# A change to a kernel

A Trainium2 kernel in Tile. Each change is traced through the code before it is run; then its result is given, and at the end why.

## The inputs

The reference program's inputs, by name, type and shape:

~~~text
x: float32 [384, 1024]
src: int32 [6528]
dst: int32 [6528]
edge_type_5: int32 [6528]
L0_gnn_edge_type_weights: float32 [4]
L0_gnn_wq: float32 [1024, 1024]
L0_gnn_bq: float32 [1024]
L0_gnn_wk: float32 [1024, 1024]
L0_gnn_bk: float32 [1024]
L0_gnn_wv: float32 [1024, 1024]
L0_gnn_bv: float32 [1024]
L0_gnn_wiq: float32 [1024, 1024]
L0_gnn_biq: float32 [1024]
L0_gnn_wik: float32 [1024, 1024]
L0_gnn_bik: float32 [1024]
L0_gnn_wiv: float32 [1024, 1024]
L0_gnn_biv: float32 [1024]
L0_gnn_wo: float32 [1024, 1024]
L0_gnn_bo: float32 [1024]
L0_ffn_clip_x: float32 [1]
L0_ffn_clip_down: float32 [1]
L0_ffn_w_gate: float32 [352, 1024]
L0_ffn_w_up: float32 [352, 1024]
L0_ffn_w_down: float32 [1024, 352]
~~~

## The kernel

This version passes the check below. Parts that the changes do not touch are left out, as marked.

~~~python
from contextlib import ExitStack
from itertools import chain, islice
import concourse.bass as bass
import concourse.tile as tile
from concourse import mybir
from concourse._compat import with_exitstack
from concourse.masks import make_identity
F32 = mybir.dt.float32
BF16 = mybir.dt.bfloat16
I32 = mybir.dt.int32
I8 = mybir.dt.int8
AF = mybir.ActivationFunctionType
ALU = mybir.AluOpType
AX = mybir.AxisListType
PSUM = bass.MemoryType.PSUM
P = 128
N = 384
NT = N // P
F = 1024
KC = F // P
E = 6528
EC = E // P
GROUP = 4
FIRST = 2
HN = N // 2
HK = KC // 2
WARM = 36
LATE = 4
ON_VECTOR = 384
H = 16
D = F // H
I = 352
ICS = [(0, 128), (128, 128), (256, 96)]
EPS = 1e-5
QMAX = 127.0
SCALE = 0.125
NO_EDGE = -8e30
def row_bcast(ap, n):
    return bass.AP(tensor=ap.tensor, offset=ap.offset, ap=[[0, P], [1, n]])
@with_exitstack
def gnn_ffn_kernel(ctx: ExitStack, tc: tile.TileContext, a: dict, out: bass.AP):
    nc = tc.nc
    const = ctx.enter_context(tc.tile_pool(name="const", bufs=1))
    small = ctx.enter_context(tc.tile_pool(name="small", bufs=2))
    act = ctx.enter_context(tc.tile_pool(name="act", bufs=5))
    w = ctx.enter_context(tc.tile_pool(name="w", bufs=8))
    ffn = ctx.enter_context(tc.tile_pool(name="ffn", bufs=1))
    rows_p = ctx.enter_context(tc.tile_pool(name="rows", bufs=3))
    ps_mm = ctx.enter_context(tc.tile_pool(name="ps_mm", bufs=2, space=PSUM))
    ps_tp = ctx.enter_context(tc.tile_pool(name="ps_tp", bufs=2, space=PSUM))
    ctx.enter_context(tc.manual_schedule(engines={mybir.EngineType.PE, mybir.EngineType.SP, mybir.EngineType.Pool}))
    def load_w(name, j):
        wt = w.tile([P, F], F32, name="wt")
        nc.sync.dma_start(wt, a[name][j])
        return wt
    x = act.tile([P, NT, F], F32, name="actT")
    for t in range(NT):
        if t == NT - 1:
            wq_first = [load_w("wq", o) for o in range(FIRST)]
        nc.sync.dma_start(x[:, t, :], a["x"][t * P : (t + 1) * P, :])
    bias_rows = const.tile([6 * KC, P], F32)
    etw = const.tile([P, 4], F32)
    clip = const.tile([P, 2], F32)
    ident = const.tile([P, P], F32)
    make_identity(nc, ident)
    turned = ctx.enter_context(tc.tile_pool(name="turned", bufs=1))
    ph1_stack = ExitStack()
    ph1 = ph1_stack.enter_context(tc.tile_pool(name="ph1", bufs=2))
    edges_i = ph1.tile([EC, 3, P], I32, name="edges_i", bufs=1)
    nc.gpsimd.dma_start(bias_rows[: 5 * KC], a["biases"])
    nc.gpsimd.dma_start(bias_rows[5 * KC :], a["L0_gnn_biv"].rearrange("(c p) -> c p", p=P))
    nc.gpsimd.dma_start(etw, row_bcast(a["L0_gnn_edge_type_weights"], 4))
    nc.gpsimd.dma_start(clip[:, 0:1], row_bcast(a["L0_ffn_clip_x"], 1))
    nc.gpsimd.dma_start(clip[:, 1:2], row_bcast(a["L0_ffn_clip_down"], 1))
    for j, name in enumerate(("src", "dst", "edge_type_5")):
        nc.gpsimd.dma_start(edges_i[:, j, :], a[name].rearrange("(c p) -> c p", p=P))
    ahead = ph1.tile([P, GROUP * P], F32, name="ahead", bufs=1)
    nc.gpsimd.iota(ahead, pattern=[[1, GROUP * P]], base=0, channel_multiplier=-1, allow_small_or_imprecise_dtypes=True)
    nowhere = const.tile([P, EC], F32)
    nc.gpsimd.iota(nowhere, pattern=[[P, EC]], base=1 << 20, channel_multiplier=1, allow_small_or_imprecise_dtypes=True)
    quarter_eps = const.tile([P, 1], F32)
    nc.vector.memset(quarter_eps, 0.25 * EPS)
    def rstd_of(rstd, var, name, beside=None):
        u = small.tile([P, 1], F32, name=f"u{name}")
        nc.scalar.activation(u, var, AF.Sqrt, bias=quarter_eps, scale=0.25)
        quarter = small.tile([P, 1], F32, name=f"quarter{name}")
        nc.vector.tensor_scalar(quarter, var, 0.25, 0.25 * EPS, op0=ALU.mult, op1=ALU.add)
        if beside:
            beside()
        r0 = small.tile([P, 1], F32, name=f"r{name}")
        nc.vector.reciprocal(r0, u)
        s1 = small.tile([P, 1], F32, name=f"s{name}")
        nc.vector.scalar_tensor_tensor(s1, r0, quarter, u, op0=ALU.mult, op1=ALU.add)
        nc.vector.reciprocal(rstd, s1)
    def all_max(col, ps_tile, factor=None):
        nc.tensor.transpose(ps_tile, col.to_broadcast([P, P]), ident)
        m = small.tile([P, 1], F32, name="allmax")
        if factor is None:
            nc.vector.tensor_reduce(m, ps_tile, axis=AX.X, op=ALU.max)
        else:
            scaled = small.tile([P, P], F32, name="allscaled", bufs=1)
            nc.vector.tensor_tensor_reduce(
                scaled, ps_tile, factor.to_broadcast([P, P]), 1.0, 0.0, op0=ALU.mult, op1=ALU.max, accum_out=m
            )
        return m
    w_scale = ffn.tile([P, 2, 3], F32)
    wd_scale = ffn.tile([P, KC], F32)
    nc.gpsimd.memset(w_scale, 0.0)
    mask = ffn.tile([P, NT, N], F32)
    sig = ffn.tile([P, 2], F32)
    per_max = ffn.tile([P, 5], F32)
    ident_b = const.tile([P, P], BF16)
    later = ph1.tile([P, GROUP * P], F32, name="later", bufs=1)
    bias = const.tile([P, 6 * KC], F32)
    w8 = const.tile([P, 4], F32)
    def right_sums(src, pool, name, in_place=True):
        b11, b21, b12, b22 = src[:, :HK, :HN], src[:, HK:, :HN], src[:, :HK, HN:], src[:, HK:, HN:]
        new = pool.tile([P, 3 if in_place else 4, HK, HN], F32, name=name, bufs=1)
        t2, t3, t4 = (new[:, j] for j in range(3))
        t1 = b12 if in_place else new[:, 3]
        def steps():
            for o, i0, i1 in ((t3, b22, b12), (t1, b12, b11), (t2, b22, t1), (t4, b21, t2)):
                for k in range(0, HK, 2):
                    nc.vector.tensor_sub(o[:, k : k + 2], i0[:, k : k + 2], i1[:, k : k + 2])
                    yield
        return (b11, b21, b22, t1, t2, t3, t4), steps()
    def left_sums(wa, wb, pool):
        half = HK * P
        s1 = pool.tile([P, half], F32, name="s1")
        s2 = pool.tile([P, half], F32, name="s2")
        def steps():
            nc.vector.tensor_add(s1, wb[:, :half], wb[:, half:])
            yield
            nc.vector.tensor_sub(s2, s1, wa[:, :half])
            yield
            nc.vector.tensor_sub(wb[:, :half], wa[:, :half], wb[:, :half])
            yield
        return (s1, s2), steps()
    freed = []
    def project2(wa, wb, sums, right, da, db, bias_a, bias_b, pool, name, aside=None):
        half = HK * P
# ... lines 142 to 144 left out
        def product(left, r):
            z = pool.tile([P, HN], F32, name=name)
            for k in range(HK):
                nc.tensor.matmul(
                    z, left[:, k * P : (k + 1) * P], r[:, k, :], start=(k == 0), stop=(k == HK - 1)
                )
                yield
            return z
        def other():
            if aside:
                aside()
        def add(dst, z, b, with_):
            nc.vector.scalar_tensor_tensor(dst, z, b, with_, op0=ALU.add, op1=ALU.add)
        z = yield from product(wa[:, :half], b11)
        nc.scalar.copy(a1, z)
        other()
        z = yield from product(s2, t2)
        freed.append(nc.vector.tensor_add(b1, z, a1).ins)
        other()
        z = yield from product(wa[:, half:], b21)
        add(a1, z, bias_a, a1)
        nc.vector.tensor_sub(wa[:, half:], wa[:, half:], s2)
        other()
        z = yield from product(s1, t1)
        nc.scalar.activation(b2, z, AF.Identity, bias=bias_b)
        add(a2, z, bias_a, b1)
        other()
        z = yield from product(wb[:, :half], t3)
# ... lines 173 to 178 left out
        z = yield from product(wb[:, half:], t4)
        add(b1, z, bias_b, b1)
        other()
        yield
    def in_turn(*steps):
        steps = list(steps)
        while steps:
            for s in list(steps):
                try:
                    yield next(s)
                except StopIteration:
                    steps.remove(s)
    def run(steps):
        for _ in steps:
            pass
    xnT = act.tile([P, KC, N], F32, name="actT")
    qT = act.tile([P, KC, N], F32, name="actT")
    kT = act.tile([P, KC, N], F32, name="actT")
    vT = act.tile([P, KC, N], F32, name="actT")
    with ph1_stack:
        key_row_d = tc.dram_tile([1, E], F32, name="key_row_d")
        mask_d = tc.dram_tile([N * N, 1], F32, name="mask_d")
        key_row = ph1.tile([EC, P], F32, name="key_row", bufs=1)
        key_b = []
        def load_keys():
            c0 = len(key_b) * 4 * GROUP
            part = ph1.tile([P, 4 * GROUP * P], F32, name="key_b", bufs=3)
            n = min(4 * GROUP, EC - c0) * P
            nc.gpsimd.dma_start(part[:, :n], row_bcast(key_row_d[:, c0 * P : c0 * P + n], n))
            key_b.append(part)
        ed = const.tile([P, 3, EC], F32)
        key = const.tile([P, EC], F32)
        value = const.tile([P, EC], F32)
        edges_f = ph1.tile([EC, 3, P], F32, name="edges_f", bufs=1)
        ps_p = ph1_stack.enter_context(tc.tile_pool(name="ps_p", bufs=4, space=PSUM))
# ... lines 214 to 216 left out
        root = small.tile([P, 1], F32, name="root")
        nc.vector.memset(root, 1.0)
        nc.scalar.activation(root, root, AF.Sqrt)
        mv1 = small.tile([P, NT, 2], F32, name="mv1")
        rstd1 = small.tile([P, NT], F32, name="rstd1")
        pm_first = [ps_mm.tile([P, N], F32, name="mm") for _ in range(FIRST)]
        def row_stats(t):
            st = small.tile([P, 2, 6], F32, name="st")
            for j in range(2):
                nc.vector.bn_stats(st[:, j, :], x[:, t, j * 512 : (j + 1) * 512])
            nc.vector.bn_aggr(mv1[:, t, :], st.rearrange("p a b -> p (a b)"))
            rstd_of(rstd1[:, t : t + 1], mv1[:, t, 1:2], "1")
        def normalise(t):
            xn = rows_p.tile([P, F], F32, name="row")
            for j in range(2):
                hs = slice(j * 512, (j + 1) * 512)
                nc.vector.tensor_scalar(
                    xn[:, hs], x[:, t, hs], mv1[:, t, 0:1], rstd1[:, t : t + 1], op0=ALU.subtract, op1=ALU.mult
                )
            return xn
        def turn(t, xn, g):
            pt = ps_tp.tile([P, 4, P], F32, name="tp")
            for j in range(4):
                c = 4 * g + j
                nc.tensor.transpose(pt[:, j, :], xn[:, c * P : (c + 1) * P], ident)
            for j in range(0, 4, 2):
                c = 4 * g + j
                nc.scalar.copy(xnT[:, c : c + 2, t * P : (t + 1) * P], pt[:, j : j + 2, :])
        def q_first(o, t, ks=range(KC)):
            ts = slice(t * P, (t + 1) * P)
            for k in ks:
                nc.tensor.matmul(
                    pm_first[o][:, ts], wq_first[o][:, k * P : (k + 1) * P], xnT[:, k, ts],
                    start=(k == 0), stop=(k == KC - 1),
                )
        pt = ps_tp.tile([P, P], F32, name="tp")
        for _ in range(WARM):
            nc.tensor.transpose(pt, ident, ident)
        row_stats(0)
        xn = normalise(0)
# ... lines 257 to 267 left out
        nc.vector.scalar_tensor_tensor(
            key_row, edges_f[:, 0, :], float(N), edges_f[:, 1, :], op0=ALU.mult, op1=ALU.add
        )
        nc.gpsimd.dma_start(key_row_d.rearrange("a (c p) -> (a c) p", p=P), key_row)
        for _ in range(3):
            load_keys()
        nc.gpsimd.memset(mask, NO_EDGE)
        xn = normalise(2)
        q_first(0, 1)
        q_first(1, 1, range(6))
        turn(2, xn, 0)
        q_first(1, 1, range(6, KC))
        turn(2, xn, 1)
        wneg = small.tile([P, 4], F32, name="wneg")
        nc.vector.tensor_scalar(wneg, etw, -1.0, None, op0=ALU.mult)
        wnab = small.tile([P, 4], F32, name="wnab")
        nc.vector.tensor_tensor(wnab, wneg, etw, op=ALU.min)
        wexp = small.tile([P, 4], F32, name="wexp")
        nc.scalar.activation(wexp, wnab, AF.Exp)
        wln = small.tile([P, 4], F32, name="wln")
        nc.scalar.activation(wln, wexp, AF.Ln, bias=1.0)
        pt = ps_tp.tile([P, 512], F32, name="tp")
        nc.tensor.transpose(pt[:, : 6 * KC], bias_rows, ident[: 6 * KC, : 6 * KC])
        wq_next = [load_w("wq", o) for o in (2, 3)]
        sums_next, steps = left_sums(*wq_next, ph1)
        run(steps)
        nc.vector.tensor_copy(bias, pt[:, : 6 * KC])
        x_right, steps = right_sums(xnT, ph1, "x_right", in_place=False)
        run(steps)
        q_first(0, 2)
        nc.scalar.activation(qT[:, 0, :], pm_first[0], AF.Identity, bias=bias[:, 0:1])
        pt = ps_tp.tile([P, 3, EC], F32, name="tp")
        for j in range(3):
            nc.tensor.transpose(pt[:, j, :], edges_f[:, j, :], ident[:EC, :EC])
        nc.vector.tensor_copy(ed, pt)
        q_first(1, 2)
        nc.scalar.activation(qT[:, 1, :], pm_first[1], AF.Identity, bias=bias[:, 1:2])
        nc.vector.scalar_tensor_tensor(key, ed[:, 0, :], float(N), ed[:, 1, :], op0=ALU.mult, op1=ALU.add)
        def tables():
            wpos = small.tile([P, 4], F32, name="wpos")
            nc.vector.tensor_scalar(wpos, etw, 0.0, None, op0=ALU.max)
            nc.vector.tensor_copy(ident_b, ident)
            nc.vector.tensor_scalar(later, ahead, 0.0, None, op0=ALU.is_gt)
            yield
            ty = ph1.tile([P, EC], F32, name="ty", bufs=1)
            nc.vector.tensor_scalar(ty, ed[:, 2, :], -1.0, None, op0=ALU.add)
            wrap = ph1.tile([P, EC], F32, name="wrap", bufs=1)
            nc.vector.tensor_scalar(wrap, ty, 0.0, 4.0, op0=ALU.is_lt, op1=ALU.mult)
            yield
            ty1 = ph1.tile([P, EC], F32, name="ty1", bufs=1)
            nc.vector.tensor_add(ty1, ty, wrap)
            ty2 = ph1.tile([P, EC], F32, name="ty2", bufs=1)
            nc.vector.tensor_scalar(ty2, ty1, 0.0, 3.0, op0=ALU.max, op1=ALU.min)
            yield
            off = ph1.tile([P, P], F32, name="off", bufs=1)
            nc.vector.tensor_scalar(off, ident, 0.0, NO_EDGE, op0=ALU.is_equal, op1=ALU.mult)
            wsp = small.tile([P, 4], F32, name="wsp")
            nc.vector.tensor_add(wsp, wpos, wln)
            nc.vector.tensor_scalar(w8, wsp, 1.0 / SCALE, None, op0=ALU.mult)
            yield
            for t in range(NT):
                nc.vector.scalar_tensor_tensor(
                    mask[:, t, t * P : (t + 1) * P], ident, w8[:, 3:4], off, op0=ALU.mult, op1=ALU.add
                )
            yield
            nc.gpsimd.dma_start(mask_d.rearrange("(t p m) a -> p t (m a)", t=NT, p=P), mask)
            nc.vector.tensor_scalar(value, ty2, 0.0, w8[:, 0:1], op0=ALU.is_equal, op1=ALU.mult)
            for k in range(1, 4):
                vk = small.tile([P, EC], F32, name="vk")
# ... lines 337 to 339 left out
        dup = const.tile([P, EC], F32)
        place = const.tile([P, EC], I32)
        def mask_groups():
            before = []
            landed = mybir.DependencyInfo(mybir.DependencyClass.Sync, mybir.DependencyReason.DATA)
            for c0 in range(0, EC, GROUP):
# ... lines 346 to 348 left out
                for c in range(c0, c0 + n):
                    left = (c0 + n - c) * P
                    junk = ph1.tile([P, GROUP * P], F32, name="junk")
# ... lines 352 to 357 left out
                kept = small.tile([P, n], F32, name="kept")
                nc.vector.scalar_tensor_tensor(kept, dup[:, cs], 0.0, key[:, cs], op0=ALU.is_equal, op1=ALU.mult)
                gone = small.tile([P, n], F32, name="gone")
# ... lines 361 to 363 left out
                for c in range(c0, c0 + n):
                    ins = nc.gpsimd.indirect_dma_start(
                        out=mask_d, out_offset=bass.IndirectOffsetOnAxis(ap=place[:, c : c + 1], axis=0),
                        in_=value[:, c : c + 1], in_offset=None, bounds_check=N * N - 1, oob_is_err=False,
                    )
                    for other in group:
                        tc.declare_no_dep(ins.ins, other.ins, reason="distinct places in the mask")
                    for other in before:
                        tc.add_manual_dep(ins.ins, other.ins.name, landed, reason="the last of equal edges wins")
                    group.append(ins)
                before = group
                if c0 + n - k0 == 4 * GROUP and len(key_b) * 4 * GROUP < EC:
                    load_keys()
                yield
            back = nc.gpsimd.dma_start(mask, mask_d.rearrange("(t p m) a -> p t (m a)", t=NT, p=P))
            for other in before:
                tc.add_manual_dep(back.ins, other.ins.name, landed, reason="the mask is whole")
        groups = mask_groups()
        def bias_of(b):
            return bias[:, b * KC : (b + 1) * KC]
        todo = [(name, o) for name in ("wq", "wk", "wv", "wiq") for o in range(0, KC, 2)][FIRST // 2 :]
        todo.append(("wik", 0))
        q2 = act.tile([P, KC, N], F32, name="actT")
        work = {
            name: (x_right, dst, bias_of(j)) for j, (name, dst) in enumerate((("wq", qT), ("wk", kT), ("wv", vT)))
        }
        for i, (name, o) in enumerate(todo[:-1]):
            (wa, wb), sums = wq_next, sums_next
            right, dst, cols = work[name]
            if name == "wq" and o == FIRST:
                aside = tables()
            elif name == "wiq" and o == KC - 2:
                aside = k_steps
            else:
                aside = islice(groups, GROUP + 1)
            wq_next = [load_w(todo[i + 1][0], todo[i + 1][1] + j) for j in range(2)]
            sums_next, steps = left_sums(*wq_next, turned if todo[i + 1][0] == "wik" else ph1)
            if name == "wv" and o == KC - 4:
                q_right, q_steps = right_sums(qT, ph1, "right")
                work["wiq"] = (q_right, q2, bias_of(3))
            if name == "wv" and o >= KC - 4:
                steps = in_turn(steps, islice(q_steps, 4))
            if name == "wiq" and o == KC - 4:
                k_right, k_steps = right_sums(kT, turned, "k_right")
                steps = in_turn(steps, islice(k_steps, 4))
            aside = in_turn(aside, steps)
            run(project2(
                wa, wb, sums, right, dst[:, o], dst[:, o + 1], cols[:, o : o + 1], cols[:, o + 1 : o + 2], ps_p, "p",
                lambda: next(aside, None),
            ))
            run(aside)
            if i == 0:
                nc.scalar.activation(sig, clip, AF.Sigmoid)
                nc.scalar.activation(per_max[:, 0:1], sig[:, 0:1], AF.Copy, scale=1.0 / QMAX)
                nc.scalar.activation(
                    per_max[:, 1:5], sig[:, 1:2].to_broadcast([P, 4]), AF.Copy, scale=1.0 / QMAX
                )
        run(groups)
    ffn_w = ctx.enter_context(tc.tile_pool(name="ffn_w", bufs=1))
    wgT = ffn_w.tile([P, KC, I], BF16)
    wuT = ffn_w.tile([P, KC, I], BF16)
    wdT = ffn_w.tile([P, 3, F], BF16)
    wd_late = ffn_w.tile([P, LATE, I], BF16)
    v2 = act.tile([P, NT, F], F32, name="actT")
    outT = act.tile([P, KC, N], F32, name="actT")
    def quantise_rows(wn, rows, n, scale, on_scalar=False, wq=None):
        mx = small.tile([P, 1], F32, name="wmx")
        nc.vector.tensor_reduce(mx[:rows], wn[:rows, :n], axis=AX.X, op=ALU.max, apply_absolute_value=True)
        nc.vector.tensor_scalar(scale, mx[:rows], 1.0 / QMAX, None, op0=ALU.mult)
        rs = small.tile([P, 1], F32, name="wrs")
        nc.vector.reciprocal(rs[:rows], scale)
        w8b = rows_p.tile([P, F], I8, name="w8b", bufs=1)
        nc.scalar.activation(w8b[:rows, :n], wn[:rows, :n], AF.Copy, scale=rs[:rows])
        if wq is None:
            wq = rows_p.tile([P, F], BF16, name="wqi", bufs=2)
        if on_scalar:
            nc.scalar.copy(wq[:rows, :n], w8b[:rows, :n])
        else:
            nc.vector.tensor_copy(wq[:rows, :n], w8b[:rows, :n])
        return wq
    units = [(name, m, ic) for m, name in enumerate(("L0_ffn_w_gate", "L0_ffn_w_up")) for ic in range(3)]
    units += [("L0_ffn_w_down", 2, c) for c in range(KC)]
    quantised = []
    def quantising():
        ahead = []
        def load_row():
            name, m, j = units[len(ahead)]
            i0, rows = ICS[j] if m < 2 else (j * P, P)
            wn = rows_p.tile([P, F], F32, name="row")
            nc.sync.dma_start(wn[:rows, : F if m < 2 else I], a[name][i0 : i0 + rows, :])
            ahead.append(wn)
# ... lines 455 to 457 left out
        for u, (name, m, j) in enumerate(units):
# ... lines 459 to 461 left out
            if m < 2:
                rows = ICS[j][1]
                quantised.append(quantise_rows(wn, rows, F, w_scale[:rows, m, j : j + 1], on_scalar=u < 3))
            else:
                late = wd_late[:, j - KC + LATE, :] if j >= KC - LATE else None
                quantised.append(quantise_rows(wn, P, I, wd_scale[:, j : j + 1], wq=late))
            yield
    def turning():
        for u, (_, m, j) in enumerate(units[: len(units) - LATE]):
            wq = quantised[u]
            if m < 2:
                i0, rows = ICS[j]
                pt = ps_tp.tile([P, KC, P], BF16, name="tp")
                for k in range(KC):
                    nc.tensor.transpose(pt[:, k, :rows], wq[:rows, k * P : (k + 1) * P], ident_b[:rows, :rows])
                nc.scalar.copy((wgT, wuT)[m][:, :, i0 : i0 + rows], pt[:, :, :rows])
            else:
                pt = ps_tp.tile([P, 3, P], BF16, name="tp")
                for ic, (i0, rows) in enumerate(ICS):
                    nc.tensor.transpose(pt[:rows, ic, :], wq[:, i0 : i0 + rows], ident_b)
                nc.scalar.copy(wdT[:, 0:2, j * P : (j + 1) * P], pt[:, 0:2, :])
                nc.scalar.copy(wdT[:96, 2, j * P : (j + 1) * P], pt[:96, 2, :])
            yield
    prep, turns = quantising(), turning()
    next(prep)
    with ExitStack() as ph:
        at = ph.enter_context(tc.tile_pool(name="at", bufs=4))
        pair_p = ph.enter_context(tc.tile_pool(name="pair", bufs=2))
        vs = ph.enter_context(tc.tile_pool(name="vs", bufs=1))
        ps_sc = ph.enter_context(tc.tile_pool(name="ps_sc", bufs=4, space=PSUM))
        def inner_k(p):
            k2 = pair_p.tile([P, 2, N], F32, name="k2")
            if p == 0:
                (wa, wb), sums = wq_next, sums_next
            else:
                wa, wb = (load_w("wik", p + j) for j in range(2))
                sums, steps = left_sums(wa, wb, turned)
                run(steps)
            b0 = 4 * KC + p
            return k2, project2(
                wa, wb, sums, k_right, k2[:, 0], k2[:, 1], bias[:, b0 : b0 + 1], bias[:, b0 + 1 : b0 + 2],
                ps_mm, "mm",
            )
        v_left = vs.tile([P, 3, HK, P], F32, name="v_left")
        def v_left_sums():
            a11, a12, a21, a22 = (vT[:, k0 : k0 + HK, t * P : (t + 1) * P] for t in range(2) for k0 in (0, HK))
            s1, s2, s4 = (v_left[:, j] for j in range(3))
            nc.vector.tensor_add(s1, a21, a22)
            nc.vector.tensor_sub(s2, s1, a11)
            nc.vector.tensor_sub(s4, a12, s2)
            nc.vector.tensor_sub(a21, a11, a21)
        def load_v(c):
            cs = slice(c * 256, (c + 1) * 256)
            wt = []
            for j in range(2):
                wt.append(w.tile([P, F], F32, name="wt"))
                nc.sync.dma_start(
                    wt[j].rearrange("p (k o) -> p k o", k=HK),
                    a["wiv"][j * HK : (j + 1) * HK, :, cs].rearrange("k p o -> p k o"),
                )
            return [x.rearrange("p (k o) -> p k o", k=HK) for x in wt]
        def v_right_sums(wt):
            b12, b21, b22 = wt[0][:, :, P:], wt[1][:, :, :P], wt[1][:, :, P:]
            new = vs.tile([P, 4, HK, P], F32, name="v_right")
            t1, t2, t3, t4 = (new[:, j] for j in range(4))
            nc.vector.tensor_sub(t1, b12, wt[0][:, :, :P])
            nc.vector.tensor_sub(t2, b22, t1)
            nc.vector.tensor_sub(t3, b22, b12)
            nc.vector.tensor_sub(t4, b21, t2)
            return t1, t2, t3, t4
        def inner_v(c, wt, sums=None):
            c0 = c * 256
            def plain(t):
                pm = ps_mm.tile([P, 256], F32, name="mm")
                for k in range(KC):
                    nc.tensor.matmul(
                        pm, vT[:, k, t * P : (t + 1) * P], wt[k // HK][:, k % HK, :],
                        start=(k == 0), stop=(k == KC - 1),
                    )
                    if k < KC - 1:
                        yield
                freed.append(nc.vector.tensor_copy(v2[:, t, c0 : c0 + 256], pm).ins)
                yield
            def seven():
# ... lines 546 to 552 left out
                def products(*factors):
                    z = ps_mm.tile([P, 2, P], F32, name="mm")
                    for j, (left, right) in enumerate(factors):
                        for k in range(HK):
                            nc.tensor.matmul(
                                z[:, j, :], left[:, k, :], right[:, k, :], start=(k == 0), stop=(k == HK - 1)
                            )
                            yield
                    return [z[:, j, :] for j in range(2)]
# ... lines 562 to 577 left out
            return chain(plain(NT - 1), seven())
        taken = []
        def scores(q2, k2):
            e = [at.tile([P, NT, N], F32, name="e") for _ in range(2)]
            mn = [small.tile([P, NT], F32, name=f"mn{h}") for h in range(2)]
            sm = [small.tile([P, NT], F32, name=f"sm{h}") for h in range(2)]
            for ts in ((0, 1), (2,)):
                ps = {(t, h): ps_sc.tile([P, N], F32, name="sc") for t in ts for h in range(2)}
                for t in ts:
                    for h in range(2):
                        hs = slice(h * D, (h + 1) * D)
                        nc.tensor.matmul(
                            ps[t, h], q2[hs, t * P : (t + 1) * P], k2[hs, :], start=True, stop=True
                        )
                for t in ts:
                    for h in range(2):
                        s = at.tile([P, N], F32, name="s")
                        taken.append(nc.vector.tensor_tensor_reduce(
                            s, ps[t, h], mask[:, t, :], -SCALE, 3.0e38, op0=ALU.add, op1=ALU.min,
                            accum_out=mn[h][:, t : t + 1],
                        ).ins)
                        nc.scalar.activation(
                            e[h][:, t, :], s, AF.Exp, bias=mn[h][:, t : t + 1], scale=-1.0,
                            accum_out=sm[h][:, t : t + 1],
                        )
                if t < NT - 1:
                    yield e
            for h in range(2):
                rs = small.tile([P, NT], F32, name=f"rs{h}")
                nc.vector.reciprocal(rs, sm[h])
                for t in range(NT):
                    nc.vector.tensor_scalar(e[h][:, t, :], e[h][:, t, :], rs[:, t : t + 1], None, op0=ALU.mult)
            yield e
        def weigh(p, e):
            eT = [[None] * NT for _ in range(2)]
            for m in range(NT):
                for h in range(2):
                    pt = ps_tp.tile([P, N], F32, name="tp")
                    for t in range(NT):
                        nc.tensor.transpose(pt[:, t * P : (t + 1) * P], e[h][:, t, m * P : (m + 1) * P], ident)
                    eT[h][m] = at.tile([P, N], F32, name="eTs", bufs=6)
                    nc.scalar.copy(eT[h][m], pt)
                yield
            pav = ps_sc.tile([P, N], F32, name="sc")
            for m in range(NT):
                for h in range(2):
                    c0 = (2 * p + h) * D
                    nc.tensor.matmul(
                        pav[h * D : (h + 1) * D, :], v2[:, m, c0 : c0 + D], eT[h][m],
                        start=(m == 0), stop=(m == NT - 1),
                    )
            nc.vector.tensor_scalar(outT[:, p, :], pav, bias[:, 5 * KC + p : 5 * KC + p + 1], None, op0=ALU.add)
            yield
        def out_group(wo, t, g, ks, pm):
            gs = slice(g * 512, (g + 1) * 512)
            for k in ks:
                nc.tensor.matmul(
                    pm, outT[:, k, t * P : (t + 1) * P], wo[k][:, gs], start=(k == 0), stop=(k == KC - 1)
                )
                yield
        def take(steps, n):
            for _ in range(n):
                if next(steps, "end") == "end":
                    return
        NP = H // 2
        k2_next, first = inner_k(0)
        run(first)
        e_before = None
        for p in range(NP):
            if p % 2 == 0:
                k2 = k2_next
            sc = scores(q2[:, p], k2[:, p % 2])
            wg = weigh(p - 1, e_before) if p else iter(())
            if p == NP - 1:
                early = [(t, g, ps_mm.tile([P, 512], F32, name="mm")) for t, g in ((0, 0), (0, 1))]
# ... lines 653 to 656 left out
            else:
                if p:
                    with tc.issue_after(taken[-1]):
                        fill = inner_v(p // 2, v_next, v_right_sums(v_next))
                else:
                    fill = inner_v(0, load_v(0))
                n = 7 * HK + 1 + KC if p else NT * KC
            if p % 2 and p < NP - 1:
                v_next = load_v(p // 2 + 1)
            if p == NP - 2:
                x = act.tile([P, NT, F], F32, name="actT")
                bo_b = w.tile([P, F], F32, name="wt")
                nc.sync.dma_start(bo_b, row_bcast(a["L0_gnn_bo"], F))
                for t in range(NT):
                    nc.sync.dma_start(x[:, t, :], a["x"][t * P : (t + 1) * P, :])
            done = 0
            def fill_to(sixteenths):
                nonlocal done
                upto = n * sixteenths // 16
                take(fill, upto - done)
                done = upto
            def turn_prepared(at):
                if at in ((12,) if p == 0 else (2,) if p in (1, 3) else (2, 14)):
                    take(turns, 1)
            def quantise_prepared(at):
                if at in ((2, 6, 12) if p == 0 else (2,) if p in (1, 3) else (2, 14)):
                    if p or at == 12:
                        with tc.issue_after(freed[-1] if p and at == 2 else taken[-1]):
                            take(prep, 1)
                    else:
                        take(prep, 1)
            fill_to(3 if p % 2 else 2)
            turn_prepared(2)
            if p == 0:
                quantise_prepared(2)
            next(sc)
            for j, m in enumerate((6, 9, 12)):
                fill_to(m)
                turn_prepared(m)
                quantise_prepared(m)
                if p and m == 6:
                    quantise_prepared(2)
                take(wg, 1)
                if p == NP - 2:
                    for g in range(2):
                        gs = slice(g * 512, (g + 1) * 512)
                        nc.vector.tensor_add(x[:, j, gs], x[:, j, gs], bo_b[:, gs])
            if p == NP - 2:
                wo = [load_w("wo", k) for k in range(KC)]
            fill_to(14)
            turn_prepared(14)
            run(fill)
            if p == 0:
                with tc.issue_after(taken[-1]):
                    v_left_sums()
            e_before = next(sc)
            quantise_prepared(14)
            take(wg, 1)
        wg = weigh(NP - 1, e_before)
        third = (1, 0, ps_sc.tile([P, 512], F32, name="sc"))
        more = out_group(wo, *third[:2], range(NP - 1), third[2])
        take(more, 4)
        for t, g, pm in early:
            run(out_group(wo, t, g, [NP - 2], pm))
        early.append(third)
        for _ in range(NT):
            take(wg, 1)
            take(more, 1)
        run(wg)
        early.append((1, 1, ps_sc.tile([P, 512], F32, name="sc")))
        run(out_group(wo, *early[-1][:2], range(NP - 1), early[-1][2]))
        ctx.enter_context(
            tc.manual_schedule(engines={mybir.EngineType.DVE, mybir.EngineType.Activation})
        )
        xn = act.tile([P, NT, F], F32, name="actT")
        row_max = small.tile([P, NT], F32, name="row_max")
        open_groups = {(t, g): pm for t, g, pm in early}
        def residual(t, c0, width, part, pm, st, hi, before):
            cs = slice(c0, c0 + width)
            nc.vector.tensor_tensor_reduce(
                x[:, t, cs], pm[:, :width], x[:, t, cs], 1.0, before, op0=ALU.add, op1=ALU.max, accum_out=hi
            )
            for c in range(c0, c0 + width, part):
                nc.vector.bn_stats(st[:, c // part, :], x[:, t, c : c + part])
        def least(t, c0, width, lo, before):
            if before is None:
                nc.vector.tensor_reduce(lo, x[:, t, c0 : c0 + width], axis=AX.X, op=ALU.min)
            else:
                part_lo = small.tile([P, 1], F32, name="part_lo")
                nc.vector.tensor_reduce(part_lo, x[:, t, c0 : c0 + width], axis=AX.X, op=ALU.min)
                nc.vector.tensor_tensor(lo, part_lo, before, op=ALU.min)
        def normalise(t, st, row, last_least):
            nc.vector.bn_aggr(row[:, 2::4], st.rearrange("p a b -> p (a b)"))
            mean = row[:, 2:3]
            minus = small.tile([P, 1], F32, name="minus")
            nc.gpsimd.tensor_scalar(minus, mean, -1.0, None, op0=ALU.mult)
            nc.gpsimd.tensor_copy(row[:, 3:4], mean)
            rstd = small.tile([P, 1], F32, name="rstd2")
            rstd_of(rstd, row[:, 6:7], "2", last_least)
            far = small.tile([P, 4], F32, name="far")
            nc.vector.tensor_tensor_reduce(
                far, row[:, 0:4], row[:, 2:6], rstd, row_max[:, t - 1 : t] if t else 0.0,
                op0=ALU.subtract, op1=ALU.max, accum_out=row_max[:, t : t + 1],
            )
            for gs in (slice(0, 512), slice(512, F)) if t < NT - 1 else (slice(ON_VECTOR, F),):
                nc.scalar.activation(xn[:, t, gs], x[:, t, gs], AF.Identity, bias=minus)
                nc.scalar.activation(xn[:, t, gs], xn[:, t, gs], AF.Copy, scale=rstd)
            return mean, rstd
        for t in range(NT):
# ... lines 766 to 769 left out
            st = small.tile([P, F // part, 6], F32, name=f"st2_{part}")
            row = small.tile([P, 7], F32, name="row7")
            for g, (c0, width) in enumerate(groups):
                pm = open_groups.get((t, g)) if t < NT - 1 else None
                ks = [NP - 1]
                if pm is None:
                    pool, name = (ps_mm, "mm") if g < 2 else (ps_sc, "sc")
                    pm, ks = pool.tile([P, 512], F32, name=name), range(KC)
                for k in ks:
                    nc.tensor.matmul(
                        pm[:, :width], outT[:, k, t * P : (t + 1) * P], wo[k][:, c0 : c0 + width],
                        start=(k == 0), stop=(k == KC - 1),
                    )
                end = g == len(groups) - 1
                at = 0 if end else 1
                hi, lo = row[:, at : at + 1], row[:, at + 4 : at + 5]
                if 0 < g and not end:
                    residual(t, c0, width, part, pm, st, hi, hi)
                    least(t, c0, width, lo, lo)
                else:
                    residual(t, c0, width, part, pm, st, hi, -3.0e38)
                    if not end:
                        least(t, c0, width, lo, None)
            mean, rstd = normalise(t, st, row, lambda: least(t, c0, width, lo, None))
        run(prep)
    with ExitStack() as ph:
        ff = ph.enter_context(tc.tile_pool(name="ff", bufs=3))
        ps_x = ph.enter_context(tc.tile_pool(name="ps_x", bufs=4, space=PSUM))
        wd_scale_b = ff.tile([P, F], F32, name="wd_scale_b", bufs=1)
        hT = ff.tile([P, 3, N], F32, name="hT", bufs=1)
        nc.gpsimd.memset(hT[:, 2, :], 0.0)
        hmx = small.tile([P, 4], F32, name="hmx")
        nc.gpsimd.memset(hmx, 0.0)
        pt = ps_x.tile([P, 512], F32, name="x")
        xnT = [[None, None] for _ in range(NT)]
        homes = ((ps_tp, "tp"), (ps_x, "x"), (ps_mm, "mm"))
        def turn(t):
            pool, name = homes[t]
            for g in range(2):
                xnT[t][g] = pool.tile([P, 4, P], F32, name=name)
                for j in range(4):
                    c = 4 * g + j
                    nc.tensor.transpose(xnT[t][g][:, j, :], xn[:, t, c * P : (c + 1) * P], ident)
        def turn_late(j):
            pl = ps_x.tile([P, 2, 3, P], BF16, name="x")
            for u in range(2):
                for ic, (i0, rows) in enumerate(ICS):
                    nc.tensor.transpose(pl[:rows, u, ic, :], wd_late[:, j + u, i0 : i0 + rows], ident_b)
            return pl
        def copy_late(j, pl):
            c0 = (KC - LATE + j) * P
            for i0, i1, rows in ((0, 2, P), (2, 3, 96)):
                nc.vector.tensor_copy(
                    wdT[:rows, i0:i1, c0 : c0 + 2 * P].rearrange("p i (u q) -> p i u q", u=2),
                    pl[:rows, :, i0:i1, :].rearrange("p u i q -> p i u q"),
                )
        def keep_turning(n, to):
            for _ in range(n):
                nc.tensor.transpose(to, ident, ident)
        turn(0)
        turn(1)
        late_a = turn_late(0)
        keep_turning(7, pt[:, :P])
        nc.vector.tensor_scalar(
            xn[:, NT - 1, :ON_VECTOR], x[:, NT - 1, :ON_VECTOR], mean, rstd, op0=ALU.subtract, op1=ALU.mult
        )
        sx = all_max(row_max[:, NT - 1 : NT], pt[:, :P], per_max[:, 0:1])
        rx = small.tile([P, 1], F32, name="ar0")
        nc.vector.reciprocal(rx, sx)
        turn(2)
        keep_turning(9, pt[:, :P])
        late_b = turn_late(2)
        gu_scale = small.tile([P, 2, 3], F32, name="gu_scale")
        nc.gpsimd.tensor_scalar(gu_scale, w_scale, sx, None, op0=ALU.mult)
        x8 = ff.tile([P, KC, N], I8, name="x8", bufs=1)
        xqT = ff.tile([P, KC, N], BF16, name="xqT", bufs=1)
        def part(tile, t, g):
            return tile[:, 4 * g : 4 * g + 4, t * P : (t + 1) * P]
        for g in range(2):
            for t in range(NT):
                if t == 0 and g == 0:
                    nc.vector.tensor_scalar(part(x8, t, g), xnT[t][g], rx, None, op0=ALU.mult)
                else:
# ... lines 853 to 857 left out
        idle = small.tile([P, 1], F32, name="idle")
        nc.scalar.activation(idle, clip[:, 0:1], AF.Silu)
        for col, ic, c0, width in ((0, 0, 0, N), (1, 1, 0, N), (2, 2, 0, 2 * P), (3, 2, 2 * P, P)):
            i0, rows = ICS[ic]
            cs = slice(c0, c0 + width)
            pg = ps_mm.tile([P, N], F32, name="mm")
            pu = ps_x.tile([P, N], F32, name="x")
# ... lines 865 to 871 left out
            sl = ff.tile([P, N], F32, name="sl")
# ... lines 873 to 879 left out
        for g in range(2):
            pt = ps_tp.tile([P, 4, P], F32, name="tp")
# ... lines 882 to 886 left out
        def residual_first(t, gs, pool, name):
            pa = pool.tile([P, 512], F32, name=name)
            nc.tensor.matmul(pa[:, : gs.stop - gs.start], ident, x[:, t, gs], start=True, stop=False)
            return pa
        with_x[2] = residual_first(1, slice(0, 512), ps_x, "x")
        mx = small.tile([P, 1], F32, name="hmax")
        scaled = small.tile([P, 4], F32, name="hscaled")
# ... lines 894 to 896 left out
        pt = ps_tp.tile([P, P], F32, name="tp")
        sh = all_max(mx, pt)
        rh = small.tile([P, 1], F32, name="ar1")
        nc.vector.reciprocal(rh, sh)
        with_x[4] = residual_first(2, slice(0, 256), ps_tp, "tp")
        h8 = ff.tile([P, 3, N], I8, name="h8", bufs=1)
        hq = ff.tile([P, 3, N], BF16, name="hq", bufs=1)
        def cast(ics, t):
            ts = slice(t * P, (t + 1) * P)
            nc.vector.tensor_copy(hq[:, ics, ts], h8[:, ics, ts])
# ... lines 907 to 916 left out
        for t in range(NT):
            ts = slice(t * P, (t + 1) * P)
            for g in range(2):
                gs = slice(g * 512, (g + 1) * 512)
                pool, name = (ps_mm, "mm") if g == 0 else (ps_x, "x")
                pm = pool.tile([P, 512], F32, name=name)
# ... lines 923 to 926 left out
                y = ff.tile([P, 512], F32, name="y", bufs=6)
# ... lines 928 to 933 left out
        for n, width in ((2, 512), (4, 256)):
            t, ts, gs, y = late[n]
            nc.tensor.matmul(with_x[n][:, :width], ident, y[:, :width], start=False, stop=True)
            z = ff.tile([P, 512], F32, name="z", bufs=2)
            nc.scalar.copy(z[:, :width], with_x[n][:, :width])
            nc.scalar.dma_start(out[ts, gs.start : gs.start + width], z[:, :width])
        for n, c0 in ((5, 0), (4, 256)):
# ... lines 941 to 944 left out
def _out_blocks(w):
    b = w.reshape(KC, P, KC, P)
    return b.transpose(0, 3, 2, 1).reshape(KC, P, F)
def _in_blocks(w):
    return w.T.reshape(KC, P, F)
def kernel(**inputs):
# ... lines 951 to 967 left out
    for name, arr in host.items():
        arr = np.ascontiguousarray(arr)
        arrays[f"in_{name}_dram"] = arr
        aps[name] = nc.dram_tensor(
            f"in_{name}_dram", arr.shape, mybir.dt.from_np(arr.dtype), kind="ExternalInput"
        ).ap()
    out = nc.dram_tensor("out_0_dram", (N, F), F32, kind="ExternalOutput").ap()
# ... lines 975 to 979 left out
~~~

## The check

Each version is built for the chip and then run in the instruction-level simulator with its race detector on. The run must end, and the outputs must be finite and agree with the reference within bounds. A version can fail by a data race, a semaphore race, a deadlock, NaN or inf, wrong values, a read of memory that it has not written, or a refusal by the build. The simulator fills memory that was never written with NaN and refuses most reads of bytes that still belong to an earlier tile. Tile gives a tile its slot at its first write; tiles of one tag take their slots in the order in which the code first writes them, while other ready work may be reordered; a deadlock over slots is found when the kernel is built.

## Change 1, to the kernel above

~~~diff
--- before.py
+++ after.py
@@ -24,7 +24,7 @@
 FIRST = 2
 HN = N // 2
 HK = KC // 2
-WARM = 36
+WARM = 26
 LATE = 4
 ON_VECTOR = 384
 H = 16
@@ -59,8 +59,8 @@
             wq_first = [load_w("wq", o) for o in range(FIRST)]
         nc.sync.dma_start(x[:, t, :], a["x"][t * P : (t + 1) * P, :])
     bias_rows = const.tile([6 * KC, P], F32)
-    etw = const.tile([P, 4], F32)
-    clip = const.tile([P, 2], F32)
+    row = const.tile([1, 6], F32)
+    ones = const.tile([1, P], F32)
     ident = const.tile([P, P], F32)
     make_identity(nc, ident)
     turned = ctx.enter_context(tc.tile_pool(name="turned", bufs=1))
@@ -69,11 +69,11 @@
     edges_i = ph1.tile([EC, 3, P], I32, name="edges_i", bufs=1)
     nc.gpsimd.dma_start(bias_rows[: 5 * KC], a["biases"])
     nc.gpsimd.dma_start(bias_rows[5 * KC :], a["L0_gnn_biv"].rearrange("(c p) -> c p", p=P))
-    nc.gpsimd.dma_start(etw, row_bcast(a["L0_gnn_edge_type_weights"], 4))
-    nc.gpsimd.dma_start(clip[:, 0:1], row_bcast(a["L0_ffn_clip_x"], 1))
-    nc.gpsimd.dma_start(clip[:, 1:2], row_bcast(a["L0_ffn_clip_down"], 1))
     for j, name in enumerate(("src", "dst", "edge_type_5")):
         nc.gpsimd.dma_start(edges_i[:, j, :], a[name].rearrange("(c p) -> c p", p=P))
+    for c0, n, name in ((0, 4, "L0_gnn_edge_type_weights"), (4, 1, "L0_ffn_clip_x"), (5, 1, "L0_ffn_clip_down")):
+        nc.gpsimd.dma_start(row[:, c0 : c0 + n], a[name].rearrange("(a n) -> a n", a=1))
+    nc.gpsimd.memset(ones, 1.0)
     ahead = ph1.tile([P, GROUP * P], F32, name="ahead", bufs=1)
     nc.gpsimd.iota(ahead, pattern=[[1, GROUP * P]], base=0, channel_multiplier=-1, allow_small_or_imprecise_dtypes=True)
     nowhere = const.tile([P, EC], F32)
@@ -111,7 +111,9 @@
     per_max = ffn.tile([P, 5], F32)
     ident_b = const.tile([P, P], BF16)
     later = ph1.tile([P, GROUP * P], F32, name="later", bufs=1)
-    bias = const.tile([P, 6 * KC], F32)
+    NB = 6 * KC
+    bias = const.tile([P, NB + 6], F32)
+    etw, clip = bias[:, NB : NB + 4], bias[:, NB + 4 : NB + 6]
     w8 = const.tile([P, 4], F32)
     def right_sums(src, pool, name, in_place=True):
         b11, b21, b12, b22 = src[:, :HK, :HN], src[:, HK:, :HN], src[:, :HK, HN:], src[:, HK:, HN:]
@@ -287,11 +289,12 @@
         wln = small.tile([P, 4], F32, name="wln")
         nc.scalar.activation(wln, wexp, AF.Ln, bias=1.0)
         pt = ps_tp.tile([P, 512], F32, name="tp")
-        nc.tensor.transpose(pt[:, : 6 * KC], bias_rows, ident[: 6 * KC, : 6 * KC])
+        nc.tensor.transpose(pt[:, :NB], bias_rows, ident[:NB, :NB])
+        nc.tensor.matmul(pt[:, NB : NB + 6], ones, row, start=True, stop=True)
         wq_next = [load_w("wq", o) for o in (2, 3)]
         sums_next, steps = left_sums(*wq_next, ph1)
         run(steps)
-        nc.vector.tensor_copy(bias, pt[:, : 6 * KC])
+        nc.vector.tensor_copy(bias, pt[:, : NB + 6])
         x_right, steps = right_sums(xnT, ph1, "x_right", in_place=False)
         run(steps)
         q_first(0, 2)
@@ -608,6 +611,7 @@
                 for t in range(NT):
                     nc.vector.tensor_scalar(e[h][:, t, :], e[h][:, t, :], rs[:, t : t + 1], None, op0=ALU.mult)
             yield e
+        copied = []
         def weigh(p, e):
             eT = [[None] * NT for _ in range(2)]
             for m in range(NT):
@@ -626,7 +630,7 @@
                         pav[h * D : (h + 1) * D, :], v2[:, m, c0 : c0 + D], eT[h][m],
                         start=(m == 0), stop=(m == NT - 1),
                     )
-            nc.vector.tensor_scalar(outT[:, p, :], pav, bias[:, 5 * KC + p : 5 * KC + p + 1], None, op0=ALU.add)
+            copied.append(nc.vector.tensor_scalar(outT[:, p, :], pav, bias[:, 5 * KC + p : 5 * KC + p + 1], None, op0=ALU.add).ins)
             yield
         def out_group(wo, t, g, ks, pm):
             gs = slice(g * 512, (g + 1) * 512)
@@ -681,7 +685,7 @@
             def quantise_prepared(at):
                 if at in ((2, 6, 12) if p == 0 else (2,) if p in (1, 3) else (2, 14)):
                     if p or at == 12:
-                        with tc.issue_after(freed[-1] if p and at == 2 else taken[-1]):
+                        with tc.issue_after(taken[-1] if not p else freed[-1] if at == 2 else copied[-1]):
                             take(prep, 1)
                     else:
                         take(prep, 1)
@@ -710,8 +714,8 @@
                 with tc.issue_after(taken[-1]):
                     v_left_sums()
             e_before = next(sc)
+            take(wg, 1)
             quantise_prepared(14)
-            take(wg, 1)
         wg = weigh(NP - 1, e_before)
         third = (1, 0, ps_sc.tile([P, 512], F32, name="sc"))
         more = out_group(wo, *third[:2], range(NP - 1), third[2])
~~~

### Trace

1. The diff, hunk by hunk.
 - `WARM` goes from 36 to 26. It is the count of warm-up transposes of `ident` into one `ps_tp` tile.
 - Const tiles `etw` [P,4] and `clip` [P,2] go. `row` [1,6] and `ones` [1,P] come.
 - Three broadcast DMAs on Pool go. Three DMAs into `row[:, 0:4]`, `row[:, 4:5]`, `row[:, 5:6]` and a Pool memset of `ones` come.
 - `bias` grows to [P,54]. `etw` becomes `bias[:, 48:52]` and `clip` becomes `bias[:, 52:54]`.
 - A matmul writes `pt[:, 48:54]` after the bias transpose, and the copy into `bias` widens to 54 columns.
 - A list `copied` appears, and `weigh` appends its `outT` instruction to it.
 - `quantise_prepared` changes its anchor for `issue_after`.
 - At the end of a pair, `take(wg, 1)` moves before `quantise_prepared(14)`.

2. `for _ in range(WARM)`: the first trip is 0 and the last is now 25 instead of 35. Each overwrites the same `pt` from `ident`, and no printed line reads that tile. `WARM` has no other printed use. Ten fewer transposes change timing only.

3. Are the `row` DMAs well formed? `a[name].rearrange("(a n) -> a n", a=1)` gives (1,4), (1,1), (1,1). The destinations are columns 0..3, 4 and 5 of partition 0, so all six fp32 values (24 bytes) are written and the dtypes agree. They are disjoint, and the matmul that reads `row` is a tracked reader of all three. `ones` is written by the Pool memset before the matmul is traced. Both operands are complete at their first read.

4. Is the matmul legal? `nc.tensor.matmul(pt[:, NB : NB + 6], ones, row, start=True, stop=True)`: lhsT is [1,128] and rhs is [1,6], so K=1 and the output is [128,6]. Both operands sit in SBUF from partition 0, and the output is fp32 in PSUM. Each output is 1.0 times the row value, which is a broadcast to all partitions. The shapes are legal.

5. Does its `start=True` damage columns 0..47 that the transpose just wrote? Both lie in one bank: columns 0..53 take 216 of 2048 bytes. The Trainium skill's PSUM page says that `first_mm` clears the written-bits over the bank and the written quadrants, and leaves the data in place. Nothing accumulates onto columns 0..47 afterwards, so the transposed biases survive. `tensor_copy(bias, pt[:, : NB + 6])` reads columns 0..53, all written, and the copy fits the [P,54] tile.

6. Who writes `etw` before each reader? The name now denotes bytes of `bias`. The printed writer is `nc.vector.tensor_copy(bias, pt[:, : NB + 6])`. The lines in code order are:
 - `q_first(1, 1, range(6, KC))`, `turn(2, xn, 1)`
 - `nc.vector.tensor_scalar(wneg, etw, -1.0, None, op0=ALU.mult)`
 - `nc.vector.tensor_tensor(wnab, wneg, etw, op=ALU.min)`
 - `wexp`, then `wln`
 - `pt = ps_tp.tile(...)`, the transpose, the new matmul
 - `wq_next`, `left_sums`, `run(steps)`
 - `nc.vector.tensor_copy(bias, ...)`

 The hunk's context begins at `wln` and leaves these readers where they were. Both read `bias[:, 48:52]` ahead of the copy.

7. Could the scheduler put the copy first? Dependencies come from the access history in code order. At the `wneg` read there is no earlier write of `bias` to depend on. The later copy is a write after that read and must wait for it. Any freedom that the scheduler has cannot reverse a recorded write-after-read. The order is therefore fixed the wrong way.

8. Could another write cover it? `bias` is a const tile created by the changed line just before `w8`, with no memset there. The printed lines between that and `wneg` touch `x`, `xnT`, `mask`, `key_row`, `root` and `mv1`, never `bias`. Left out in between are lines 142 to 144, 173 to 178, 214 to 216 and 257 to 267. The first two groups are inside `project2`, which has not run yet. The other two are unseen, but the diff touches none of them, and in the old kernel `bias` received its data from the copy. Before the change `etw` had its own DMA-filled tile, so the early read was sound. Now a tile gets its slot at its first write, and this tile is read before it has one.

9. What follows if the read executes? It takes 16 bytes per partition that were never written. `wneg`, `wnab`, `wexp` and `wln` would inherit NaN, then `wsp`, `w8`, `value` and the mask. The unwritten read comes before any such NaN result.

10. The other readers of the views. `tables()` reads `etw` for `wpos` during the first `project2`, after the copy. `sig` reads `clip` at `i == 0`, also after it, and `nc.scalar.activation(idle, clip[:, 0:1], AF.Silu)` is far later. Biases still use columns 0..47: `bias_of(3)` ends at 32, and `5 * KC + p` at p=7 is 47. No view overlaps another.

11. Can `copied[-1]` be empty or form a cycle? At p=0 the anchor is `taken[-1]` at 12, and positions 2 and 6 have none. At p=1 only position 2 fires, with `freed[-1]`. At p=2, `weigh` advances at 6, 9 and 12, and the moved fourth `take(wg, 1)` appends before `quantise_prepared(14)`, so the list then holds entries from pairs 0 and 1. At p=7 the same fourth take appends pair 6. The anchor is always traced earlier.

12. Does the swap alter tag order? The fourth step of `weigh` takes an "sc" slot and writes `outT[:, p, :]`. Quantising, as far as printed, uses "row", "w8b", "wqi" and small tags; `quantising` is partly left out. The "sc" tile still follows the tiles of `next(sc)`. `outT` needs `v2` and `eT` products, none made by the quantising step moved behind it. No cycle appears.

13. Weighing. The matmul broadcast, its bank, the new anchors and the swap hold on the printed lines. The moved source of `etw` does not: `wneg` and `wnab` read `bias[:, 48:52]` before the only visible write, on every schedule. The forecast is a failure by reading memory that was never written, with NaN in the mask weights only as its consequence.

Verdict before the run: it reads memory that it has not written, or goes out of bounds (chance of passing: 3 in 100).

### Result

The version read memory that it had not written, or went out of bounds.

~~~text
RuntimeError: Attempt to read data for sbuf tensor bias_127 (id: 24) accessed memory that's uninitialized
~~~

## Trying a fix

Step 6 found this fault: `bias_127` is the tile `bias`, whose columns 48 to 51 `wneg` reads before the copy fills them. The `wneg` to `wln` block has to follow that copy; its only printed user, `tables()`, comes later still, so moving it disturbs least.

~~~diff
--- before.py
+++ after.py
@@ -281,4 +281,11 @@
         q_first(1, 1, range(6, KC))
         turn(2, xn, 1)
+        pt = ps_tp.tile([P, 512], F32, name="tp")
+        nc.tensor.transpose(pt[:, :NB], bias_rows, ident[:NB, :NB])
+        nc.tensor.matmul(pt[:, NB : NB + 6], ones, row, start=True, stop=True)
+        wq_next = [load_w("wq", o) for o in (2, 3)]
+        sums_next, steps = left_sums(*wq_next, ph1)
+        run(steps)
+        nc.vector.tensor_copy(bias, pt[:, : NB + 6])
         wneg = small.tile([P, 4], F32, name="wneg")
         nc.vector.tensor_scalar(wneg, etw, -1.0, None, op0=ALU.mult)
@@ -289,11 +296,4 @@
         wln = small.tile([P, 4], F32, name="wln")
         nc.scalar.activation(wln, wexp, AF.Ln, bias=1.0)
-        pt = ps_tp.tile([P, 512], F32, name="tp")
-        nc.tensor.transpose(pt[:, :NB], bias_rows, ident[:NB, :NB])
-        nc.tensor.matmul(pt[:, NB : NB + 6], ones, row, start=True, stop=True)
-        wq_next = [load_w("wq", o) for o in (2, 3)]
-        sums_next, steps = left_sums(*wq_next, ph1)
-        run(steps)
-        nc.vector.tensor_copy(bias, pt[:, : NB + 6])
         x_right, steps = right_sums(xnT, ph1, "x_right", in_place=False)
         run(steps)
~~~

Both early readers of `etw` now come after the copy that writes all 54 columns, so each waits for it. The four small tiles keep their own tags and no space is added. `wln` is still ready before `tables()` uses it. What remains is a second fault that the first one hid, such as in the new anchors on `copied` or in a left-out reader; the printed lines show none. Chance of passing: 90 in 100.

The patched version passed the check.

The run confirms that the unwritten read is gone and that the forecast's feared second fault did not show in the simulator; no chip ran the patched version. The patch cures the fault: the reads now depend on the copy. It gives up the earlier place of the `wneg` to `wln` block, while the change stays whole. The diff shows the same move from the other side: the transpose, the matmul, the `wq_next` loads with their sums and the copy now stand ahead of `wneg`.

## Why change 1 failed

The deciding rule is the check's own: memory must be written before it is read. Tile records dependencies in code order, so a copy traced after a read cannot supply it. The original kernel's early reads were sound because `etw` was its own tile, filled by a DMA traced earlier.

A chip would be harmed too (not run): `wnab` would take stale bytes, which pass through `wexp` and `wln` into `wsp`, `w8` and the mask values.

The trace in hindsight. Steps 6 and 7 decided it, and both hold. Recounted: 6 * 8 = 48 bias columns, 54 in all, 216 bytes, and the last bias column used is 47. Step 8 rested partly on left-out lines; the message settles that none of them wrote the bytes that were read. The NaN of step 9 is not shown by the failing run. The patched version passed with the K=1 matmul, the shared bank, the `copied` anchors and the moved `take(wg, 1)` unchanged, which settles those doubts for the simulator only.

To carry over. When a tile filled by an early DMA is replaced by a view of a tile filled by a later copy, list every reader of the old name in code order and check that each one follows the new write.
